# A change to a kernel

A Trainium2 kernel in raw Bass. Each change is traced through the code before it is run; then its result is given, and at the end why.

## The inputs

From the reference program:

~~~python
kernel_name = 'mk_gnn_resnorm_d4_gnn_r8_03eb74'
~~~

The reference program's inputs, by name, type and shape:

~~~text
x: float32 [1250, 1024]
src: int32 [21250]
dst: int32 [21250]
edge_type_8: int32 [21250]
L0_gnn_W: float32 [1024, 1024]
L0_gnn_b: float32 [1024]
L1_gnn_W_self0: float32 [1024, 1024]
L1_gnn_W_neigh0: float32 [1024, 1024]
L1_gnn_b0: float32 [1024]
L1_gnn_W_self1: float32 [1024, 1024]
L1_gnn_W_neigh1: float32 [1024, 1024]
L1_gnn_b1: float32 [1024]
L2_gnn_rms_w: float32 [1024]
L2_gnn_W_down: float32 [1024, 256]
L2_gnn_Wl: float32 [256, 256]
L2_gnn_Wr: float32 [256, 256]
L2_gnn_att: float32 [4, 64]
L2_gnn_W_up: float32 [256, 1024]
L3_gnn_weight: float32 [8, 1024, 1024]
L3_gnn_root: float32 [1024, 1024]
L3_gnn_bias: float32 [1024]
L3_gnn_w_gate: float32 [2048, 1024]
L3_gnn_b_gate: float32 [1024]
~~~

## The kernel

This version passes the check below. Parts that the changes do not touch are left out, as marked.

~~~python
from contextlib import ExitStack
import concourse.bass as bass
from concourse import mybir
F32 = mybir.dt.float32
F32R = mybir.dt.float32r
F16 = mybir.dt.float16
I32 = mybir.dt.int32
ALU = mybir.AluOpType
ACT = mybir.ActivationFunctionType
AX = mybir.AxisListType
N = 1250
D = 1024
NT = 10
EP = 125
ET = 170
NREL = 8
ROWS = [128] * 9 + [98]
HW = [640, 610]
HC = [[(0, 384), (384, 256)], [(0, 384), (384, 226)]]
CH = [(0, 418), (418, 416), (834, 416)]
TPAD = 1280
RPAD = 10240
LN_EPS = 1e-5
RMS_EPS = 1e-6
NEG = -3.0e38
XS = 1024.0
# ... lines 27 to 32 left out
class Queue:
# ... lines 34 to 36 left out
    def wait(self, tok):
        sem, v = tok
        if v > self.seen.get(sem, 0):
            self.seen[sem] = v
            self.items.append(lambda e: e.wait_ge(sem.h, v))
    def put(self, fn, deps, sem, k):
        last = {}
        for s, v in deps:
            last[s] = max(v, last.get(s, 0))
        for t in last.items():
            self.wait(t)
        if sem is None:
            self.items.append(fn)
            return None
        sem.n += k
        self.items.append(lambda e: fn(e).then_inc(sem.h, k))
        return (sem, sem.n)
# ... lines 54 to 56 left out
def program(nc, x, xt, src, dst, ety, w0, b0, ws0, wn0, bb0, ws1, wn1, bb1, rmsw, wdown, wl, wr, att, wup,
            wrel, root, bias, wgate, bgate, out):
    ctx = ExitStack()
    with ctx:
        def sem(name):
            return Sem(ctx.enter_context(nc.semaphore(name)))
        def at(name, shape, dt, kb):
            return nc.alloc_sbuf_tensor_at(name, shape, dt, offset=BASE + int(kb * KB))
        def dram(name, shape):
            return nc.dram_tensor(name, shape, F32, kind="Internal").ap()
        T0 = [dram(f"T0_{i}", (TPAD, N)) for i in range(3)]
        TR = dram("TR", (RPAD, N))
        EM = dram("EM", (TPAD, N * 4))
        X1 = dram("X1", (N, D))
        X2 = dram("X2", (N, D))
        HD = dram("HD", (N, D))
        ZD = dram("ZD", (N, D))
        XL = dram("XL", (N, 256))
        XR = dram("XR", (N, 256))
        PE, DV, AC, PL, SP = Queue(), Queue(), Queue(), Queue(), Queue()
        P, V, A, G = sem("P"), sem("V"), sem("A"), sem("G")
        dmas = []
        def dsem(name):
            s = sem(name)
            dmas.append(s)
            return s
        def pe(fn, *deps):
            return PE.put(fn, deps, P, 1)
        def dv(fn, *deps, chain=True):
            if chain:
                DV.wait((V, V.n))
            return DV.put(fn, deps, V, 1)
        def ac(fn, *deps):
            return AC.put(fn, deps, A, 1)
        def pl(fn, *deps):
            return PL.put(fn, deps, G, 1)
        def dma(q, s, o, i, *deps, scattered=False):
            return q.put(lambda e: e.dma_start(o, i, allow_slow_non_contiguous=scattered), deps, s, 16)
        def barrier(also=()):
            for q in (PE, DV, AC, SP):
                for s in (P, V, A, *bar_dmas, *also):
                    q.wait((s, s.n))
        banks = [ctx.enter_context(nc.psum_tensor(f"ps{i}", [128, 512], F32)) for i in range(8)]
        free = [[] for _ in range(8)]
        turn = [0]
        def bank(n=8):
            b = turn[0] % n
            turn[0] += 1
            return b, banks[b]
        def mm(b, ap, pairs, *deps):
            for t in (*free[b], *deps):
                PE.wait(t)
            n = len(pairs)
            for q, (l, r) in enumerate(pairs):
                f = (lambda e, l=l, r=r, q=q: e.matmul(ap, l, r, start=(q == 0), stop=(q == n - 1)))
                tok = PE.put(f, (), P if q == n - 1 else None, 1)
            return tok
        ident = at("ident", [128, 128], F32, 0)
        lmask = at("lmask", [128, 128], F32, 0.5)
        zero = at("zero", [128, 250], F32, 1)
        neg = at("neg", [128, 250], F32, 2)
        bc = at("bc", [128, D], F32, 3)
# ... lines 119 to 125 left out
        tt = [at(f"tt{i}", [128, 256], F32, 11.75 + i) for i in range(5)]
# ... lines 127 to 136 left out
        dinv = at("dinv", [128, 10], F32, 18.09375)
        rms = at("rms", [128, 10], F32, 18.15625)
        t10 = at("t10", [128, 10], F32, 18.21875)
        mvb = at("mvb", [128, NT, 2], F32, 18.28125)
        rsd = at("rsd", [128, NT], F32, 18.375)
        vpe = at("vpe", [128, NT], F32, 18.4375)
        nmr = at("nmr", [128, NT], F32, 18.5)
        stb = at("stb", [128, NT, 4, 6], F32, 18.5625)
        O = 19.5
        g_zero = pl(lambda e: e.memset(zero[:, :], 0.0))
        g_neg = pl(lambda e: e.memset(neg[:, :], NEG))
# ... lines 148 to 154 left out
        pl(lambda e: e.iota(trash_i[:, 1:2], pattern=[[0, 1]], base=NREL * N * N, channel_multiplier=1))
        g_const = pl(lambda e: e.memset(onesf[:, :], 1.0))
        def fill(s, table, value, r0, r1, *deps):
            n = (r1 - r0) // 128 * (table.shape[1] // 250)
            return dma(SP, s, table[r0:r1, :].rearrange("(p a) (b f) -> p (a b) f", p=128, f=250),
                       value[:, None, :].broadcast_to([128, n, 250]), *deps)
        s_e = dsem("s_e")
# ... lines 162 to 178 stand in the diff
        dv(lambda e: e.tensor_copy(onesr[:, :], onesf[:, :]), chain=False)
        dv(lambda e: e.scalar_tensor_tensor(out=key[:, 0, :], in0=ef[:, 1, :], scalar=float(N), in1=ef[:, 0, :],
                                            op0=ALU.mult, op1=ALU.add))
        dv(lambda e: e.scalar_tensor_tensor(out=key[:, 1, :], in0=ef[:, 2, :], scalar=float(N), in1=ef[:, 0, :],
                                            op0=ALU.mult, op1=ALU.add))
        t_key = dv(lambda e: e.scalar_tensor_tensor(out=key[:, 1, :], in0=key[:, 1, :], scalar=float(N),
                                                    in1=ef[:, 1, :], op0=ALU.mult, op1=ALU.add))
        t_adr = {}
        def dedupe(w, t0, n):
            for g in range(t0, t0 + n, 4):
                ts = list(range(g, min(g + 4, t0 + n)))
                b, ps = bank()
                for t in free[b]:
                    PE.wait(t)
# ... lines 193 to 195 left out
                for m, t in enumerate(ts):
                    pv = ps[0:EP, 125 * m:125 * m + 125]
                    dv(lambda e, pv=pv, t=t: e.tensor_scalar(
                        out=eqj[:, 0, :], in0=pv, scalar1=key[:, w, t:t + 1], scalar2=0.0, op0=ALU.is_equal,
                        op1=ALU.add, accum_out=cnt[:, w, t:t + 1]), tok)
                    last = dv(lambda e, pv=pv, t=t: e.scalar_tensor_tensor(
# ... lines 202 to 207 stand in the diff
                                         scalar2=-1.0, op0=ALU.subtract, op1=ALU.mult))
            dv(lambda e: e.tensor_tensor(ef[:, w, s], ef[:, w, s], dup[:, w, s], ALU.mult))
            tok = dv(lambda e: e.tensor_tensor(adr[:, w, s], ef[:, w, s], key[:, w, s], ALU.add))
# ... lines 211 to 217 stand in the diff
                out=flat, out_offset=bass.IndirectOffsetOnAxis(ap=adr[:, w, t:t + 1], axis=0),
# ... lines 219 to 231 stand in the diff
                b, ps = bank()
                tok = mm(b, ps[0:r, :], [(xin[:, k, 128 * i:128 * i + r], wt[:, k, 512 * j:512 * j + 512])
                                         for k in range(8)], t_w0)
# ... lines 235 to 264 stand in the diff
            scatter(s_tr, TR, 1, t, RPAD * N - 1, t_z1, (s_tr, s_tr.n), t_adr[1, t])
        t_tr = (s_tr, s_tr.n)
        pv = psd[:, 0:20].rearrange("p (i c) -> p i c", c=2)
        dv(lambda e: e.tensor_copy(deg[:, 0:9], pv[:, 0:9, 0]), t_d)
        free[bd] = [dv(lambda e: e.tensor_copy(deg[0:98, 9:10], pv[0:98, 9:10, 0]))]
        def rsqrt(y, v, t, deps=()):
            s = ac(lambda e: e.activation(y, v, ACT.Sqrt), (V, V.n), *deps)
            dv(lambda e: e.reciprocal(y, y), s)
            dv(lambda e: e.tensor_tensor(t, v, y, ALU.mult))
            dv(lambda e: e.tensor_tensor(t, t, y, ALU.mult))
            dv(lambda e: e.tensor_scalar(out=t, in0=t, scalar1=-0.5, scalar2=1.5, op0=ALU.mult, op1=ALU.add))
            return dv(lambda e: e.tensor_tensor(y, y, t, ALU.mult))
        def stats(i, j, v, deps):
            return dv(lambda e: e.bn_stats(stb[0:ROWS[i], i, j, :], v), *deps, chain=False)
        def aggregate(i, n):
            r = ROWS[i]
            return dv(lambda e: e.bn_aggr(mvb[0:r, i, :], stb[0:r, i, 0:n, :].rearrange("p a b -> p (a b)")))
        def rstd(i0, i1):
            dv(lambda e: e.tensor_scalar(out=vpe[:, i0:i1], in0=mvb[:, i0:i1, 1], scalar1=LN_EPS, scalar2=None, op0=ALU.add))
            rsqrt(rsd[:, i0:i1], vpe[:, i0:i1], nmr[:, i0:i1])
            return dv(lambda e: e.scalar_tensor_tensor(out=nmr[:, i0:i1], in0=mvb[:, i0:i1, 0], scalar=-1.0,
                                                       in1=rsd[:, i0:i1], op0=ALU.mult, op1=ALU.mult))
# ... lines 287 to 290 left out
        for i in range(NT):
            r = ROWS[i]
            t1 = ac(lambda e, i=i, r=r: e.mul(yhi[0:r, i, :], yraw[0:r, i, :], dis[0:r, i:i + 1]), t_dis)
            t_y.append(dv(lambda e, i=i, r=r: e.scalar_tensor_tensor(
                out=ylo[0:r, i, :], in0=yraw[0:r, i, :], scalar=dis[0:r, i:i + 1], in1=yhi[0:r, i, :].bitcast(F32),
                op0=ALU.mult, op1=ALU.subtract), t1, chain=False))
        dv(lambda e: e.tensor_scalar(out=dinv[:, 0:9], in0=dinv[:, 0:9], scalar1=1.0, scalar2=None, op0=ALU.max))
        dv(lambda e: e.tensor_scalar(out=dinv[0:98, 9:10], in0=dinv[0:98, 9:10], scalar1=1.0, scalar2=None, op0=ALU.max))
        dv(lambda e: e.reciprocal(dinv[:, 0:9], dinv[:, 0:9]))
        dv(lambda e: e.reciprocal(dinv[0:98, 9:10], dinv[0:98, 9:10]))
        xT = at("xT", [128, 8, N], F32, O)
# ... lines 302 to 308 stand in the diff
            r = ROWS[i]
            for h in range(2):
                b, ps = bank()
                for t in (*free[b], *deps):
                    PE.wait(t)
                for m in range(4):
                    k = 4 * h + m
                    f = (lambda e, k=k, m=m, ps=ps: e.transpose(
                        ps[:, 128 * m:128 * m + r], tile[0:r, 128 * k:128 * k + 128], ident[0:r, 0:r]))
                    tok = PE.put(f, (), P if m == 3 else None, 1)
                pv = ps[:, :].rearrange("p (m c) -> p m c", m=4)[:, :, 0:r]
                s = (slice(None), slice(4 * h, 4 * h + 4), slice(128 * i, 128 * i + r))
                if split:
                    t = ac(lambda e, pv=pv, s=s: e.activation(xth[s], pv, ACT.Copy), tok)
                    free[b] = [dv(lambda e, pv=pv, s=s: e.tensor_tensor(xtl[s], pv, xth[s].bitcast(F32), ALU.subtract),
                                  t, chain=False)]
# ... lines 325 to 353 stand in the diff
        for i in range(NT):
            r, a = ROWS[i], i % 4
            t_x = dma(SP, s_xr[a], zt[a][0:r, :], x[128 * i:128 * i + r, :], *used[a])
            for j in range(2):
                b, ps = bank()
                c = slice(512 * j, 512 * j + 512)
# ... lines 360 to 363 left out
                    op0=ALU.mult, op1=ALU.add), tok, t_x, chain=False)]
                stats(i, j, zt[a][0:r, c], free[b])
            aggregate(i, 2)
            t_rs = rstd(i, i + 1)
            t_n[i] = ac(lambda e, i=i, r=r, a=a: e.activation(
                zt[a][0:r, :], zt[a][0:r, :], ACT.Identity, scale=rsd[0:r, i:i + 1], bias=nmr[0:r, i:i + 1]), t_rs)
# ... lines 370 to 390 stand in the diff
        wp = [at(f"wp{i}", [128, 8, 128], F32, O + 179.5 + 4 * i) for i in range(2)]
# ... lines 392 to 399 stand in the diff
            for m in range(2):
                a = wturn[0] % 2
                wturn[0] += 1
                t0 = dma(SP, s_wp[a], wp[a][:, :, :], w[2 * q + m], *wp_used[a])
                c = slice(128 * m, 128 * m + 128)
                t1 = ac(lambda e, a=a, c=c: e.activation(wb[n][:, 0, :, c], wp[a][:, :, :], ACT.Copy), t0, *wb_used[n])
                t2 = dv(lambda e, a=a, c=c: e.tensor_tensor(wb[n][:, 1, :, c], wp[a][:, :, :],
                                                            wb[n][:, 0, :, c].bitcast(F32), ALU.subtract), t1, chain=False)
                wp_used[a] = [t2]
            return t2
        def three(i, n):
# ... lines 411 to 532 stand in the diff
            b, ps = bank()
# ... lines 534 to 542 stand in the diff
        def logits(z, tmp, tgt, m, xa, xb, *deps):
            pr = z.shape[0]
            dv(lambda e: e.tensor_tensor(z, xa, xb, ALU.add), *deps, chain=False)
            dv(lambda e: e.scalar_tensor_tensor(out=tmp.rearrange("p m f -> p (m f)"), in0=z.rearrange("p m f -> p (m f)"),
                                                scalar=0.2, in1=z.rearrange("p m f -> p (m f)"), op0=ALU.mult,
                                                op1=ALU.max))
# ... lines 549 to 553 left out
        s_ed = dsem("s_ed")
# ... lines 555 to 563 left out
        s_g = [dsem(f"s_g{i}") for i in range(2)]
        s_sc = dsem("s_sc")
        t_ee = {}
        used = [[], []]
# ... lines 568 to 573 left out
        for t in range(ET):
# ... lines 575 to 580 left out
            if m == NB - 1:
                last = logits(gl[a][:, :, :], gr[a][:, :, :],
# ... lines 583 to 588 left out
                put_logits(t - LAG)
        for t in range(ET - LAG, ET):
            put_logits(t)
        t_sc = (s_sc, s_sc.n)
        for k in range(NT):
            rk = ROWS[k]
# ... lines 595 to 601 stand in the diff
        NPT = 11
        pt = [at(f"pt{i}", [128, 4, 128], F32, O + 128 + 2 * i) for i in range(NPT)]
        gn = at("gn", [128, NT, 256], F32, O + 160.25)
        gT = at("gT", [128, 2, N], F32, O + 170.25)
        wu = at("wu", [128, 2, D], F32, O + 180.25)
        mx = at("mx", [128, 2, 4], F32, O + 69.5)
        rd = at("rd", [128, 2, 4], F32, O + 69.5625)
        s_eb = [dsem(f"s_eb{i}") for i in range(2)]
        t_wu = dma(SP, s_wd, wu[:, :, :], wup.rearrange("(k p) n -> p k n", p=128))
        t_exp, t_eb, eb_used, t_max = {}, {}, [[], []], {}
        pt_used = [[] for _ in range(NPT)]
        pb_used = [[] for _ in range(6)]
        pturn = [0]
        parts_of, t_sum, t_gn = {}, {}, {}
        def load_logits(i):
# ... lines 617 to 631 stand in the diff
            r, s = ROWS[i], (4 * i + h) % 6
            parts_of[i, h] = []
            for g in range(3):
                ks = list(range(4 * g, min(4 * g + 4, NT)))
                b, ps = bank(6)
                for t in (*free[b], t_exp[i, h]):
                    PE.wait(t)
# ... lines 639 to 644 left out
                for kk, rk in ([(ks, 128)] if g < 2 else [(ks[0:1], 128), (ks[1:2], 98)]):
                    m0 = kk[0] - ks[0]
                    pv = ps[0:rk, :].rearrange("p (m c) -> p m c", m=4)[:, m0:m0 + len(kk), 0:r]
                    last = dv(lambda e, n=n, kk=kk, rk=rk, m0=m0, pv=pv: e.tensor_tensor(
# ... lines 649 to 654 left out
        def weighted_sum(i, h):
            r, b = ROWS[i], 6 + i % 2
            prs = parts_of[i, h]
            tok = mm(b, banks[b][0:r, 65 * h:65 * h + 65],
                     [(pt[n][0:ROWS[k], m, 0:r], xlx[0:ROWS[k], k, h, :]) for n, k, m, _ in prs], prs[-1][3])
            for n, _, _, _ in prs:
                pt_used[n] = [tok]
            t_sum[i] = tok
        def normalise(i):
            r, a, b = ROWS[i], i % 2, 6 + i % 2
            pv = banks[b][0:r, 0:260].rearrange("p (h c) -> p h c", h=4)
# ... lines 666 to 672 left out
        def turn_back(i):
            r = ROWS[i]
            b, ps = bank(6)
            for t in (*free[b], t_gn[i]):
                PE.wait(t)
            for k in range(2):
                f = (lambda e, k=k: e.transpose(
                    ps[:, 128 * k:128 * k + r], gn[0:r, i, 128 * k:128 * k + 128], ident[0:r, 0:r]))
                tok = PE.put(f, (), P if k == 1 else None, 1)
            free[b] = [ac(lambda e: e.activation(
# ... lines 683 to 689 stand in the diff
        for g, (i, h) in enumerate(heads):
            turn_over(i, h)
            if g + 2 < len(heads):
                i2, h2 = heads[g + 2]
# ... lines 694 to 707 stand in the diff
        t_gT = (A, A.n)
        z3 = [at(f"z3{i}", [128, D], F32, O + 4 * i) for i in range(NT)]
        s_2l = dsem("s_2l")
        t_2l = [dma(SP, s_2l, z3[i][0:ROWS[i], :], X2[128 * i:128 * i + ROWS[i], :], *eb_used[0],
                    *(eb_used[1] if i > 3 else ())) for i in range(NT)][-1]
        bar_dmas = [*s_eb, s_wd]
        barrier()
# ... lines 715 to 726 left out
        s_ar = [dsem(f"s_ar{i}") for i in range(4)]
        s_wq = [dsem(f"s_wq{i}") for i in range(3)]
        s_br = dsem("s_br")
# ... lines 730 to 735 left out
        def load_counts(n, k):
            (h, rel), q, rk = halves[n], (NT * n + k) % 4, ROWS[k]
            w = HW[h]
            t0 = dma(SP, s_ar[q], ar[q][0:rk, 0:w], TR[rel * N + 128 * k:rel * N + 128 * k + rk, 640 * h:640 * h + w],
# ... lines 740 to 765 left out
        for i in range(NT):
            r = ROWS[i]
            for j in range(2):
# ... lines 769 to 771 left out
                free[b] = [dv(lambda e, r=r, i=i, c=c, ps=ps: e.tensor_tensor(z3[i][0:r, c], ps[0:r, :], z3[i][0:r, c], ALU.add),
                              tok, t_2l, chain=False)]
# ... lines 774 to 776 left out
            if i in (4, 9):
                t_rs = rstd(i - 4, i + 1)
                for q in range(i - 4, i + 1):
                    r = ROWS[q]
                    t1 = ac(lambda e, r=r, q=q: e.activation(z3[q][0:r, :], z3[q][0:r, :], ACT.Identity,
# ... lines 782 to 859 left out
        on = [at(f"on{i}", [128, D], F32, O + 80 + 4 * i) for i in range(5)]
        s_out = dsem("s_out")
# ... lines 862 to 871 left out
        for h in range(2):
            tiles = [[5 * h, 5 * h + 1, 5 * h + 2], [5 * h + 3, 5 * h + 4]]
            for f in range(8):
                for c, (o0, cn) in enumerate(HC[h]):
                    b, ps = bank()
                    for t in free[b]:
                        PE.wait(t)
# ... lines 879 to 889 left out
            def gate(o, c, c0, o0, cn, b, ps, tok):
# ... lines 891 to 893 left out
                for t in free[bx]:
                    PE.wait(t)
# ... lines 896 to 899 left out
                t2 = dv(lambda e: e.scalar_tensor_tensor(
# ... lines 901 to 916 left out
            for m, i in enumerate(range(5 * h, 5 * h + 5)):
                r = ROWS[i]
                for j in range(2):
                    b, ps = bank()
                    for t in (*free[b], t_r):
                        PE.wait(t)
# ... lines 923 to 943 left out
        for s in dmas:
            SP.wait((s, s.n))
# ... lines 946 to 963 left out
        dv(lambda e, i=i: e.tensor_tensor(zg[0:r, i, :].rearrange("p (h d) -> p h d", h=4), xlx[0:r, i, :, 0:64],
                                          xrn[0:r, i, :].rearrange("p (h d) -> p h d", h=4), ALU.add), dep)
        dv(lambda e, i=i: e.scalar_tensor_tensor(out=zh[0:r, i, :], in0=zg[0:r, i, :], scalar=0.2, in1=zg[0:r, i, :],
                                                 op0=ALU.mult, op1=ALU.max))
        dv(lambda e, i=i: e.tensor_tensor(zg[0:r, i, :], zh[0:r, i, :], atb[0:r, :], ALU.mult))
# ... lines 969 to 975 left out
def kernel(**inputs):
# ... lines 977 to 981 left out
    for name in _INS:
# ... lines 983 to 990 left out
        args.append(nc.dram_tensor(f"in_{name}", a.shape, mybir.dt.from_np(a.dtype), kind="ExternalInput").ap())
    args.append(nc.dram_tensor("out_0", (N, D), F32, kind="ExternalOutput").ap())
# ... lines 993 to 995 left out
~~~

## The check

Each version is built for the chip and then run in the instruction-level simulator with its race detector on. The run must end, and the outputs must be finite and agree with the reference within bounds. A version can fail by a data race, a semaphore race, a deadlock, NaN or inf, wrong values, a read of memory that it has not written, or a refusal by the build. The simulator fills memory that was never written with NaN and refuses most reads of bytes that still belong to an earlier tile. The race detector takes semaphore waits and drains, with what follows from them, as order. Queue order serves between TensorE's matmuls and transposes, except in the row-tile case below; on another engine it does not order a compute instruction's write after an earlier compute instruction's read, whatever the distance. It also counts as data races, when nothing orders them, two engines on one PSUM bank and 32-partition quadrant, reads included; two matmuls from different row tiles of one tiling mode into one bank and quadrant; and two Pool instructions in which different Q7 cores both read or both write the same 16 partitions, the cores being counted from each operand's start partition. A wait on an engine's compute instruction covers its earlier compute instructions. Most reads of SBUF or PSUM bytes last written under another tensor's name are refused, padding included.

## Change 1, to the kernel above

~~~diff
--- before.py
+++ after.py
@@ -162,17 +162,19 @@
         for n, a in enumerate((src, dst, ety)):
             t_e = dma(SP, s_e, ei[:, n, :], a.rearrange("(p t) -> p t", t=ET))
         s_z0 = [dsem(f"s_z0{i}") for i in range(3)]
-        t_z0 = [fill(s_z0[i], T0[i], zero, 0, TPAD, g_zero) for i in range(3)]
+        t_z0 = []
+        for i in range(3):
+            t_z0.append(fill(s_z0[i], T0[i], zero, 0, TPAD, *(t_z0[-1:] or [g_zero])))
         s_w0 = dsem("s_w0")
-        xin = at("xin", [128, 8, N], F32, O + 80)
-        wt = at("wt", [128, 8, D], F32, O + 137)
-        dma(SP, s_w0, xin[:, :, :], xt)
+        wt = at("wt", [128, 8, D], F32, O + 40)
+        xin = at("xin", [128, 8, N], F32, O + 72)
+        dma(SP, s_w0, xin[:, :, :], xt, t_z0[2])
         t_w0 = dma(SP, s_w0, wt[:, :, :], w0)
         s_bc = dsem("s_bc")
         t_b = dma(SP, s_bc, bc[:, :], b0.rearrange("(a n) -> a n", a=1).broadcast_to([128, D]))
         s_z1 = dsem("s_z1")
-        for c in range(3):
-            fill(s_z1, TR, zero, 1280 * c, 1280 * c + 1280)
+        for c in range(4):
+            fill(s_z1, TR, zero, 1280 * c, 1280 * c + 1280, t_w0)
         t_ef = dv(lambda e: e.tensor_copy(ef[:, :, :], ei[:, :, :]), t_e)
         dv(lambda e: e.tensor_copy(trash[:, :], trash_i[:, :]), g_const, chain=False)
         dv(lambda e: e.tensor_copy(ident16[:, :], ident[:, :]), chain=False)
@@ -202,6 +204,7 @@
                         out=eqj[:, 1, :], in0=pv, scalar=key[:, w, t:t + 1], in1=lmask[0:EP, 0:125],
                         op0=ALU.is_equal, op1=ALU.mult, accum_out=dup[:, w, t:t + 1]))
                 free[b] = [last]
+                yield
             s = slice(t0, t0 + n)
             dv(lambda e: e.tensor_scalar(out=dup[:, w, s], in0=dup[:, w, s], scalar1=1.0, scalar2=None, op0=ALU.min))
             dv(lambda e: e.tensor_scalar(out=ef[:, w, s], in0=key[:, w, s], scalar1=trash[0:EP, w:w + 1],
@@ -211,7 +214,8 @@
             for t in range(t0, t0 + n):
                 t_adr[w, t] = tok
         for q in range(10):
-            dedupe(0, 17 * q, 17)
+            for _ in dedupe(0, 17 * q, 17):
+                pass
         def scatter(s, table, w, t, bound, *deps):
             flat = table.rearrange("a b -> (a b)").rearrange("(c d) -> c d", d=1)
             return PL.put(lambda e: e.indirect_dma_start(
@@ -219,13 +223,15 @@
                 in_=cnt[:, w, t:t + 1], in_offset=None, bounds_check=bound, oob_is_err=True, compute_op=ALU.add),
                 deps, s, 16)
         s_t0 = [dsem(f"s_t0{i}") for i in range(3)]
-        for t in range(ET):
-            s = s_t0[t % 3]
-            scatter(s, T0[t % 3], 0, t, TPAD * N - 1, t_z0[t % 3], (s, s.n), t_adr[0, t])
+        order = ([0] * 9 + [0, 1] * 9 + [1, 2, 0] * ET)[:ET]
+        for t, n in enumerate(order):
+            s = s_t0[n]
+            scatter(s, T0[n], 0, t, TPAD * N - 1, t_z0[n], (s, s.n), t_adr[0, t])
         t_t0 = [(s, s.n) for s in s_t0]
         bar_dmas = []
         yraw = at("yraw", [128, NT, D], F32, O)
         t_ones = dv(lambda e: e.memset(mvb[:, :, :], 1.0), chain=False)
+        more = (None for q in range(5) for _ in dedupe(1, 34 * q, 34))
         for i in range(NT):
             r = ROWS[i]
             for j in range(2):
@@ -235,30 +241,34 @@
                 free[b] = [dv(lambda e, i=i, j=j, r=r, ps=ps: e.tensor_tensor(
                     yraw[0:r, i, 512 * j:512 * j + 512], ps[0:r, :], bc[0:r, 512 * j:512 * j + 512], ALU.add),
                     tok, t_b, chain=False)]
-        for q in range(5):
-            dedupe(1, 34 * q, 34)
+                for _ in range(2):
+                    next(more, None)
+        for _ in more:
+            pass
         bp = at("bp", [128, NT, N], F32R, O + 137)
-        slab = [[at(f"slab{a}{i}", [128, N], F32, O + 40 + 5 * (3 * a + i)) for i in range(3)] for a in range(2)]
-        s_sl = [[dsem(f"s_sl{a}{i}") for i in range(3)] for a in range(2)]
-        used = [[], []]
+        slab = [at(f"slab{i}", [128, N], F32, O + 111.5 + 5 * i) for i in range(5)]
+        s_sl = [dsem(f"s_sl{i}") for i in range(5)]
+        used = [[] for _ in range(5)]
         bd, psd = bank()
         t_ones = dv(lambda e: e.memset(deg[:, :], 1.0))
         for k in range(NT):
-            r, a = ROWS[k], k % 2
-            toks = [dma(SP, s_sl[a][n], slab[a][n][0:r, :], T0[n][128 * k:128 * k + r, :], t_t0[n], *used[a])
-                    for n in range(3)]
-            t0 = dv(lambda e, a=a, r=r: e.tensor_tensor(slab[a][0][0:r, :], slab[a][0][0:r, :], slab[a][1][0:r, :], ALU.add),
-                    *toks, chain=False)
-            t1 = dv(lambda e, a=a, r=r, k=k: e.scalar_tensor_tensor(
-                out=bp[0:r, k, :], in0=slab[a][0][0:r, :], scalar=1.0, in1=slab[a][2][0:r, :], op0=ALU.mult, op1=ALU.add,
-                accum_out=dinv[0:r, k:k + 1]), t0, t_ones, chain=False)
-            used[a] = [t1]
+            r = ROWS[k]
+            sl = [(3 * k + n) % 5 for n in range(3)]
+            toks = [dma(SP, s_sl[a], slab[a][0:r, :], T0[n][128 * k:128 * k + r, :], t_t0[n], *used[a])
+                    for n, a in enumerate(sl)]
+            t0 = dv(lambda e, sl=sl, r=r: e.tensor_tensor(slab[sl[0]][0:r, :], slab[sl[0]][0:r, :], slab[sl[1]][0:r, :],
+                                                          ALU.add), *toks[0:2], chain=False)
+            t1 = dv(lambda e, sl=sl, r=r, k=k: e.scalar_tensor_tensor(
+                out=bp[0:r, k, :], in0=slab[sl[0]][0:r, :], scalar=1.0, in1=slab[sl[2]][0:r, :], op0=ALU.mult,
+                op1=ALU.add, accum_out=dinv[0:r, k:k + 1]), t0, toks[2], t_ones, chain=False)
+            used[sl[1]] = [t0]
+            used[sl[0]] = used[sl[2]] = [t1]
             t_bp = dv(lambda e, r=r, k=k: e.tensor_tensor(
                 bp[0:r, k, 128 * k:128 * k + r], bp[0:r, k, 128 * k:128 * k + r].bitcast(F32), ident[0:r, 0:r], ALU.add))
         for i in range(NT):
             t_d = mm(bd, psd[0:ROWS[i], 2 * i:2 * i + 2],
                      [(bp[0:ROWS[k], k, 128 * i:128 * i + ROWS[i]], onesr[0:ROWS[k], :]) for k in range(NT)], t_bp)
-        for c in range(3, 8):
+        for c in range(4, 8):
             t_z1 = fill(s_z1, TR, zero, 1280 * c, 1280 * c + 1280)
         s_tr = dsem("s_tr")
         for t in range(ET):
@@ -302,7 +312,7 @@
         xtl = at("xtl", [128, 8, N], F32R, O)
         xth = at("xth", [128, 8, N], F32R, O + 39.25)
         am = at("am", [128, NT, N], F32R, O + 78.5)
-        zt = [at(f"zt{i}", [128, D], F32, O + 121 + 4 * i) for i in range(4)]
+        zt = [at(f"zt{i}", [128, D], F32, kb) for i, kb in enumerate((3, 11.75, O + 128, O + 132))]
         s_xr = [dsem(f"s_xr{i}") for i in range(4)]
         s_xo = [dsem(f"s_xo{i}") for i in range(4)]
         def transpose_rows(i, tile, deps, split):
@@ -325,29 +335,31 @@
                 else:
                     free[b] = [ac(lambda e, pv=pv, s=s: e.activation(xT[s], pv, ACT.Copy), tok)]
             return tok
-        def turn_counts(k):
-            rk = ROWS[k]
+        def turn_counts(d):
+            r = ROWS[d]
             for g in range(3):
                 b, ps = bank()
-                ds = list(range(4 * g, min(4 * g + 4, NT)))
+                ks = list(range(4 * g, min(4 * g + 4, NT)))
                 for t in free[b]:
                     PE.wait(t)
-                for m, d in enumerate(ds):
-                    f = (lambda e, m=m, d=d, ps=ps: e.transpose(
-                        ps[0:rk, 128 * m:128 * m + ROWS[d]],
-                        bp[0:ROWS[d], d, 128 * k:128 * k + rk].bitcast(F32), ident[0:ROWS[d], 0:ROWS[d]]))
-                    tok = PE.put(f, (), P if d == ds[-1] else None, 1)
-                w = sum(ROWS[d] for d in ds)
-                o = am[0:rk, k, 512 * g:512 * g + w]
-                later = [t for u in used for t in u] if k >= 8 else []
-                if g == k // 4:
-                    t = dv(lambda e, ps=ps, o=o, w=w: e.tensor_copy(o, ps[0:rk, 0:w]), tok, *later, chain=False)
-                    free[b] = [t]
-                    blk = am[0:rk, k, 128 * k:128 * k + rk]
-                    dv(lambda e: e.tensor_tensor(blk, blk.bitcast(F32), ident[0:rk, 0:rk], ALU.subtract), t, chain=False)
-                else:
-                    free[b] = [ac(lambda e, ps=ps, o=o, w=w: e.activation(o, ps[0:rk, 0:w], ACT.Copy), tok, *later)]
-        used = [[] for _ in range(4)]
+                for m, k in enumerate(ks):
+                    f = (lambda e, m=m, k=k, ps=ps: e.transpose(
+                        ps[0:ROWS[k], 128 * m:128 * m + r], bp[0:r, d, 128 * k:128 * k + ROWS[k]].bitcast(F32),
+                        ident[0:r, 0:r]))
+                    tok = PE.put(f, (), P if k == ks[-1] else None, 1)
+                for k0, n, rk in ((4 * g, 4, 128),) if g < 2 else ((8, 1, 128), (9, 1, 98)):
+                    pv = ps[0:rk, :].rearrange("p (m c) -> p m c", m=4)[:, k0 - 4 * g:k0 - 4 * g + n, 0:r]
+                    o = am[0:rk, k0:k0 + n, 128 * d:128 * d + r]
+                    if g == 1:
+                        t = dv(lambda e, pv=pv, o=o: e.tensor_copy(o, pv), tok, chain=False)
+                    else:
+                        t = ac(lambda e, pv=pv, o=o: e.activation(o, pv, ACT.Copy), tok)
+                    if k0 <= d < k0 + n:
+                        blk = am[0:r, d, 128 * d:128 * d + r]
+                        dv(lambda e: e.tensor_tensor(blk, blk.bitcast(F32), ident[0:r, 0:r], ALU.subtract), t, chain=False)
+                free[b] = [t]
+            return tok
+        used = [[t_bp] for _ in range(4)]
         t_n = {}
         def turn_x1(i):
             used[i % 4].append(transpose_rows(i, zt[i % 4], [t_n[i]], i >= 8))
@@ -370,21 +382,11 @@
             used[a] = [dma(AC, s_xo[a], X1[128 * i:128 * i + r, :], zt[a][0:r, :], t_n[i])]
             if i > 0:
                 turn_x1(i - 1)
-        for k in range(8):
-            turn_counts(k)
-            t1 = ac(lambda e, k=k: e.activation(xth[:, k, 0:1024], xT[:, k, 0:1024], ACT.Copy), (P, P.n))
-            dv(lambda e, k=k: e.tensor_tensor(xtl[:, k, 0:1024], xT[:, k, 0:1024], xth[:, k, 0:1024].bitcast(F32),
-                                              ALU.subtract), t1, chain=False)
-            if k == 4:
-                turn_x1(9)
-        turn_counts(8)
-        turn_counts(9)
-        t_xt = (V, V.n)
-        s_em = dsem("s_em")
-        for c in range(2):
-            t_em = fill(s_em, EM, neg, 640 * c, 640 * c + 640, g_neg)
-        bar_dmas = [*s_xr, *s_xo]
-        barrier()
+        t_bp_read = {}
+        turn_x1(9)
+        for d in (8, 9, 2, 3, 4, 5, 6, 7, 0, 1):
+            t_bp_read[d] = turn_counts(d)
+        t_x1 = (P, P.n)
         hhi = at("hhi", [128, NT, 256], F32R, O + 127.5)
         hlo = at("hlo", [128, NT, 256], F32R, O + 137.5)
         wb = [at(f"wb{i}", [128, 2, 8, 256], F32R, O + 147.5 + 16 * i) for i in range(2)]
@@ -392,8 +394,8 @@
         s_wp = [dsem(f"s_wp{i}") for i in range(2)]
         s_ho = [dsem(f"s_ho{i}") for i in range(5)]
         s_tx = [dsem(f"s_tx{i}") for i in range(5)]
-        wp_used = [[], []]
-        wb_used = [[], []]
+        wp_used = [[t_bp_read[9]], [t_bp_read[9]]]
+        wb_used = [[t_bp_read[5]], [t_bp_read[7]]]
         tt_used = [[] for _ in range(5)]
         wturn, tturn = [0], [0]
         def load_w(w, q, n):
@@ -411,122 +413,171 @@
             s = slice(128 * i, 128 * i + ROWS[i])
             return [p for k in range(8) for p in ((xth[:, k, s], wb[n][:, 0, k, :]), (xth[:, k, s], wb[n][:, 1, k, :]),
                                                   (xtl[:, k, s], wb[n][:, 0, k, :]))]
-        def sage(ws, wn, bias_v, dest, inner, first):
-            t_b = dma(SP, s_bc, bc[:, :], bias_v.rearrange("(a n) -> a n", a=1).broadcast_to([128, D]))
-            t_n, t_s = first
+        def sage(ws, wn, t_n, ready, finish):
+            t_xi = {0: ready(0)}
             for q in range(4):
-                cq = slice(256 * q, 256 * q + 256)
                 for i in range(NT):
                     r = ROWS[i]
+                    if q == 0 and i + 1 < NT:
+                        t_xi[i + 1] = ready(i + 1)
                     b, ps = bank()
-                    tok = mm(b, ps[0:r, 0:256], three(i, 0), t_n)
+                    tok = mm(b, ps[0:r, 0:256], three(i, 0), *t_n, *t_xi[i])
                     t1 = ac(lambda e, i=i, r=r, ps=ps: e.activation(hhi[0:r, i, :], ps[0:r, 0:256], ACT.Copy), tok)
                     t_h = dv(lambda e, i=i, r=r, ps=ps: e.tensor_tensor(
                         hlo[0:r, i, :], ps[0:r, 0:256], hhi[0:r, i, :].bitcast(F32), ALU.subtract), t1, chain=False)
                     free[b] = [t_h]
+                    if q == 0 and i == 8:
+                        t_s = [load_w(ws, 0, 1)]
                 wb_used[0] = [tok]
                 for i in range(NT):
-                    r, a = ROWS[i], tturn[0] % 5
-                    tturn[0] += 1
+                    r = ROWS[i]
                     b, ps = bank()
-                    mm(b, ps[0:r, 0:256], three(i, 1), t_s)
+                    mm(b, ps[0:r, 0:256], three(i, 1), *t_s)
                     tok = mm(b, ps[0:r, 256:512], [(am[0:ROWS[k], k, 128 * i:128 * i + r], h[0:ROWS[k], k, :])
-                                                   for k in range(NT) for h in (hhi, hlo)], t_h)
-                    if inner:
-                        t0 = dv(lambda e, r=r, a=a, cq=cq, ps=ps: e.tensor_tensor(
-                            tt[a][0:r, :], ps[0:r, 0:256], bc[0:r, cq], ALU.add), tok, t_b, *tt_used[a], chain=False)
-                    else:
-                        t_x = dma(SP, s_tx[a], tt[a][0:r, :], X1[128 * i:128 * i + r, cq], *tt_used[a])
-                        t0 = dv(lambda e, r=r, a=a, cq=cq, ps=ps: e.tensor_tensor(
-                            tt[a][0:r, :], tt[a][0:r, :], bc[0:r, cq], ALU.add), t_x, t_b, chain=False)
-                        t0 = dv(lambda e, r=r, a=a, ps=ps: e.tensor_tensor(
-                            tt[a][0:r, :], tt[a][0:r, :], ps[0:r, 0:256], ALU.add), tok, t0, chain=False)
-                    last = dv(lambda e, i=i, r=r, a=a, ps=ps: e.scalar_tensor_tensor(
-                        out=tt[a][0:r, :], in0=ps[0:r, 256:512], scalar=dinv[0:r, i:i + 1], in1=tt[a][0:r, :],
-                        op0=ALU.mult, op1=ALU.add), t0, chain=False)
-                    free[b] = [last]
-                    if inner:
-                        last = ac(lambda e, r=r, a=a: e.activation(tt[a][0:r, :], tt[a][0:r, :], ACT.Relu), last)
-                    else:
-                        stats(i, q, tt[a][0:r, :], (last,))
-                    tt_used[a] = [dma(AC, s_ho[a], dest[128 * i:128 * i + r, cq], tt[a][0:r, :], last), (V, V.n)]
+                                                   for k in range(NT) for h in (hhi, hlo)], t_h, (A, t_am_a), (V, t_am_v))
+                    wb_used[1] = [tok]
+                    free[b] = [finish(q, i, r, ps, tok)]
                     if i == 3 and q < 3:
-                        t_n = load_w(wn, q + 1, 0)
-                wb_used[1] = [tok]
+                        t_n = [load_w(wn, q + 1, 0)]
                 if q < 3:
-                    t_s = load_w(ws, q + 1, 1)
-        bar_dmas = [*s_wp, *s_ho, s_bc]
-        sage(ws0, wn0, bb0, HD, True, (load_w(wn0, 0, 0), load_w(ws0, 0, 1)))
-        barrier()
-        lt = [at(f"lt{i}", [128, D], F32, O + 127.5 + 4 * i) for i in range(5)]
-        s_lt = [dsem(f"s_lt{i}") for i in range(5)]
-        used = [[] for _ in range(5)]
-        first = (load_w(wn1, 0, 0), load_w(ws1, 0, 1))
-        for i in range(NT):
-            r, a = ROWS[i], i % 5
-            t_l = dma(SP, s_lt[a], lt[a][0:r, :], HD[128 * i:128 * i + r, :], *used[a])
-            used[a] = [transpose_rows(i, lt[a], [t_l], True)]
-        bar_dmas = [*s_lt]
-        barrier()
-        bar_dmas = [*s_wp, *s_ho, *s_tx, s_bc]
-        sage(ws1, wn1, bb1, ZD, False, first)
-        for i in range(NT):
-            aggregate(i, 4)
-        t_rs = rstd(0, NT)
-        dv(lambda e: e.tensor_tensor(t10[:, :], rsd[:, :], rsd[:, :], ALU.mult))
-        dv(lambda e: e.tensor_tensor(t10[:, :], t10[:, :], mvb[:, :, 1], ALU.mult))
-        dv(lambda e: e.tensor_scalar(out=vpe[:, :], in0=t10[:, :], scalar1=RMS_EPS, scalar2=None, op0=ALU.add))
-        t_rms = rsqrt(rms[:, :], vpe[:, :], t10[:, :])
-        barrier()
+                    t_s = [load_w(ws, q + 1, 1)]
+        def load_bias(v, *deps):
+            return dma(SP, s_bc, bc[:, :], v.rearrange("(a n) -> a n", a=1).broadcast_to([128, D]), *deps)
+        t_am_a, t_am_v = A.n, V.n
+        first = [load_w(wn0, 0, 0)]
+        stores = [(s, s.n) for s in s_xo]
+        for q in (DV, AC, SP):
+            for t in stores:
+                q.wait(t)
+        t_b = load_bias(bb0, t_x1)
+        s_em = dsem("s_em")
+        for c in range(2):
+            t_em = fill(s_em, EM, neg, 640 * c, 640 * c + 640, g_neg)
+        def split_x1(i):
+            if i >= 8:
+                return [(A, t_am_a), (V, t_am_v)]
+            s = (slice(None), slice(None), slice(128 * i, 128 * i + 128))
+            t = ac(lambda e: e.activation(xth[s], xT[s], ACT.Copy))
+            return [dv(lambda e: e.tensor_tensor(xtl[s], xT[s], xth[s].bitcast(F32), ALU.subtract), t, chain=False)]
+        t_hd = {}
+        def finish_inner(q, i, r, ps, tok):
+            a = tturn[0] % 5
+            tturn[0] += 1
+            cq = slice(256 * q, 256 * q + 256)
+            t = dv(lambda e: e.tensor_tensor(tt[a][0:r, :], ps[0:r, 0:256], bc[0:r, cq], ALU.add),
+                   tok, t_b, *tt_used[a], chain=False)
+            last = dv(lambda e: e.scalar_tensor_tensor(
+                out=tt[a][0:r, :], in0=ps[0:r, 256:512], scalar=dinv[0:r, i:i + 1], in1=tt[a][0:r, :],
+                op0=ALU.mult, op1=ALU.add), t, chain=False)
+            t = ac(lambda e: e.activation(tt[a][0:r, :], tt[a][0:r, :], ACT.Relu), last)
+            t_st = dma(AC, s_ho[a], HD[128 * i:128 * i + r, cq], tt[a][0:r, :], t)
+            t_hd.setdefault(i, []).append(t_st)
+            tt_used[a] = [t_st]
+            return last
+        sage(ws0, wn0, first, split_x1, finish_inner)
+        NL = 4
+        lt = [at(f"lt{i}", [128, D], F32, O + 163.5 + 4 * i) for i in range(NL)]
+        s_lt = [dsem(f"s_lt{i}") for i in range(NL)]
+        lt_used = [[(P, P.n)] for _ in range(NL)]
+        t_lt = {}
+        def load_h(i):
+            r, a = ROWS[i], i % NL
+            t_lt[i] = dma(SP, s_lt[a], lt[a][0:r, :], HD[128 * i:128 * i + r, :], *lt_used[a], *t_hd[i])
+        first = [load_w(wn1, 0, 0)]
+        t_b = load_bias(bb1, (V, V.n))
+        for i in range(NL):
+            load_h(i)
+        def turn_h(i):
+            lt_used[i % NL] = wb_used[1] = [transpose_rows(i, lt[i % NL], [t_lt[i]], True)]
+            if i + NL < NT:
+                load_h(i + NL)
+            return [(A, A.n), (V, V.n)]
+        zl = [at(f"zl{i}", [128, D], F32, kb) for i, kb in enumerate(
+            (11.75, O + 147.5, O + 151.5, O + 155.5, O + 159.5, O + 179.5, O + 183.5))]
+        NZ = len(zl)
+        s_zl = [dsem(f"s_zl{i}") for i in range(NZ)]
+        s_x2 = [dsem(f"s_x2{i}") for i in range(NZ)]
+        t_zl, t_x2, z_rows = {}, {}, {}
+        t3 = [at("t31", [128, 256], F32, 1), at("t32", [128, 256], F32, 2), tt[4]]
+        def finish_outer(q, i, r, ps, tok):
+            cq = slice(256 * q, 256 * q + 256)
+            if q == 3 and i == 0:
+                slots = [*tt_used[0], *tt_used[1], *tt_used[2], *tt_used[3]], *[wb_used[0]] * 4, *[wp_used[0] + wp_used[1]] * 2
+                for m in range(NZ):
+                    rm = ROWS[m]
+                    dma(SP, s_zl[m], zl[m][0:rm, 0:768], ZD[128 * m:128 * m + rm, 0:768], *slots[m], *z_rows[m])
+                    t_zl[m] = dma(SP, s_zl[m], zl[m][0:rm, 768:1024], X1[128 * m:128 * m + rm, 768:1024])
+            kept = q == 3 and i < NZ
+            if kept:
+                o, t_x = zl[i][0:r, 768:1024], t_zl[i]
+            else:
+                a = tturn[0] % 5 if q < 3 else i - NZ + 2
+                tturn[0] += 1
+                o = (tt[a] if q < 3 else t3[i - NZ])[0:r, :]
+                t_x = dma(SP, s_tx[a], o, X1[128 * i:128 * i + r, cq], *tt_used[a], *((t_em,) if q == 3 else ()))
+            t = dv(lambda e: e.tensor_tensor(o, o, bc[0:r, cq], ALU.add), t_x, t_b, chain=False)
+            t = dv(lambda e: e.tensor_tensor(o, o, ps[0:r, 0:256], ALU.add), tok, t, chain=False)
+            last = dv(lambda e: e.scalar_tensor_tensor(out=o, in0=ps[0:r, 256:512], scalar=dinv[0:r, i:i + 1], in1=o,
+                                                       op0=ALU.mult, op1=ALU.add), t, chain=False)
+            t = stats(i, q, o, (last,))
+            if not kept:
+                z_rows.setdefault(i, []).append(dma(AC, s_ho[a], ZD[128 * i:128 * i + r, cq], o, last))
+                tt_used[a] = [z_rows[i][-1], t]
+            if q == 3:
+                aggregate(i, 4)
+                t_rs[i] = rstd(i, i + 1)
+                if kept:
+                    norm_x2(i, ())
+            return last
+        def norm_x2(i, t):
+            r, a = ROWS[i], i % NZ
+            t_x2[i] = ac(lambda e: e.activation(zl[a][0:r, :], zl[a][0:r, :], ACT.Identity, scale=rsd[0:r, i:i + 1],
+                                                bias=nmr[0:r, i:i + 1]), t_rs[i], *t)
+            t_st[i] = dma(AC, s_x2[a], X2[128 * i:128 * i + r, :], zl[a][0:r, :], t_x2[i])
+        t_rs, t_st = {}, {}
         wd = at("wd", [128, 8, 256], F32, O + 127.5)
         wlr = at("wlr", [128, 2, 2, 256], F32, O + 135.5)
-        xd = at("xd", [128, 2, N], F32, O + 140)
+        xd = at("xd", [128, 2, N], F32, O + 40)
         xlx = at("xlx", [128, NT, 4, 65], F32, O + 150)
         xrn = at("xrn", [128, NT, 256], F32, O + 160.25)
         atb = at("atb", [128, 256], F32, O + 171)
         zg = at("zg", [128, NT, 256], F32, O)
         zh = at("zh", [128, NT, 256], F32, O + 10)
         ed = at("ed", [128, NT, 4], F32, O + 20)
-        zl = [at(f"zl{i}", [128, D], F32, O + 40 + 4 * i) for i in range(5)]
-        xn = [at(f"xn{i}", [128, D], F32, O + 60 + 4 * i) for i in range(4)]
-        s_zl = [dsem(f"s_zl{i}") for i in range(5)]
-        s_x2 = [dsem(f"s_x2{i}") for i in range(5)]
         s_wd = dsem("s_wd")
-        used = [[] for _ in range(5)]
-        xn_used = [[] for _ in range(4)]
-        def load_z(i):
-            r, a = ROWS[i], i % 5
-            return dma(SP, s_zl[a], zl[a][0:r, :], ZD[128 * i:128 * i + r, :], *used[a])
-        t_z = [load_z(i) for i in range(5)]
+        sage(ws1, wn1, first, turn_h, finish_outer)
+        t_l1 = (P, P.n)
         dma(SP, s_wd, rw[:, :], rmsw.rearrange("(k p) -> p k", p=128), scattered=True)
-        dma(SP, s_wd, wd[:, :, :], wdown.rearrange("(k p) n -> p k n", p=128))
+        dma(SP, s_wd, wd[:, :, :], wdown.rearrange("(k p) n -> p k n", p=128), t_l1)
         dma(SP, s_wd, wlr[:, 0, :, :], wl.rearrange("(k p) n -> p k n", p=128))
         dma(SP, s_wd, wlr[:, 1, :, :], wr.rearrange("(k p) n -> p k n", p=128))
         t_wd = dma(SP, s_wd, atb[:, :],
-                   att.rearrange("h d -> (h d)").rearrange("(a n) -> a n", a=1).broadcast_to([128, 256]))
-        for i in range(NT):
-            r, a, m = ROWS[i], i % 5, i % 4
-            t_n = dv(lambda e, i=i, a=a, r=r: e.tensor_scalar(
-                out=zl[a][0:r, :], in0=zl[a][0:r, :], scalar1=mvb[0:r, i, 0:1], scalar2=rsd[0:r, i:i + 1],
-                op0=ALU.subtract, op1=ALU.mult), t_z[i], t_rms, chain=False)
-            t_s = ac(lambda e, i=i, a=a, m=m, r=r: e.mul(xn[m][0:r, :], zl[a][0:r, :], rms[0:r, i:i + 1]),
-                     t_n, t_rms, *xn_used[m])
-            used[a] = [dma(AC, s_x2[a], X2[128 * i:128 * i + r, :], zl[a][0:r, :], t_n), t_s]
-            xn_used[m] = [transpose_rows(i, xn[m], [t_s], False)]
-            if i + 5 < NT:
-                t_z.append(load_z(i + 5))
-        t_xt = (A, A.n)
+                   att.rearrange("h d -> (h d)").rearrange("(a n) -> a n", a=1).broadcast_to([128, 256]), t_l1)
+        dv(lambda e: e.tensor_tensor(t10[:, :], rsd[:, :], rsd[:, :], ALU.mult))
+        dv(lambda e: e.tensor_tensor(t10[:, :], t10[:, :], mvb[:, :, 1], ALU.mult))
+        dv(lambda e: e.tensor_scalar(out=vpe[:, :], in0=t10[:, :], scalar1=RMS_EPS, scalar2=None, op0=ALU.add))
+        t_rms = rsqrt(rms[:, :], vpe[:, :], t10[:, :])
         t_wd2 = dv(lambda e: e.tensor_tensor(wd[:, :, :], wd[:, :, :], rw[:, :, None].broadcast_to([128, 8, 256]), ALU.mult),
                    t_wd)
-        for o in range(2):
-            for c0, cn in CH:
-                b, ps = bank()
-                tok = mm(b, ps[:, 0:cn], [(wd[:, k, 128 * o:128 * o + 128], xT[:, k, c0:c0 + cn]) for k in range(8)],
-                         t_wd2, t_xt)
-                free[b] = [ac(lambda e, o=o, c0=c0, cn=cn, ps=ps: e.activation(
-                    xd[:, o, c0:c0 + cn], ps[:, 0:cn], ACT.Copy), tok)]
+        for i in range(NT):
+            t_p = transpose_rows(i, zl[i % NZ], [t_x2[i]], False)
+            n = i + NZ
+            if n < NT:
+                r, a = ROWS[n], n % NZ
+                t = dma(SP, s_zl[a], zl[a][0:r, :], ZD[128 * n:128 * n + r, :], t_p, t_st[i], *z_rows[n])
+                norm_x2(n, (t,))
+            if i in (3, 6, 9):
+                c0, cn = CH[i // 3 - 1]
+                t_xt = (A, A.n)
+                for o in range(2):
+                    b, ps = bank()
+                    tok = mm(b, ps[:, 0:cn], [(wd[:, k, 128 * o:128 * o + 128], xT[:, k, c0:c0 + cn]) for k in range(8)],
+                             t_wd2, t_xt)
+                    free[b] = [ac(lambda e, o=o, c0=c0, cn=cn, ps=ps: e.activation(
+                        xd[:, o, c0:c0 + cn], ps[:, 0:cn], ACT.Copy), tok)]
         t_xd = (A, A.n)
-        t_on = dv(lambda e: e.memset(xlx[:, :, :, 64:65], 1.0))
+        t_kept = [t_st[i] for i in range(NT)]
+        t_on = dv(lambda e: e.memset(xlx[:, :, :, 64:65], 1.0), t_p, *t_kept)
         s_xl = dsem("s_xl")
         for i in range(NT):
             r = ROWS[i]
@@ -534,9 +585,12 @@
             for w in range(2):
                 tok = mm(b, ps[0:r, 256 * w:256 * w + 256],
                          [(xd[:, k, 128 * i:128 * i + r], wlr[:, w, k, :]) for k in range(2)], t_xd, t_wd)
-            dv(lambda e, i=i, r=r, ps=ps: e.tensor_copy(
-                xlx[0:r, i, :, 0:64], ps[0:r, 0:256].rearrange("p (h d) -> p h d", h=4)), tok, chain=False)
-            t0 = dv(lambda e, i=i, r=r, ps=ps: e.tensor_copy(xrn[0:r, i, :], ps[0:r, 256:512]), chain=False)
+            dv(lambda e, i=i, r=r, ps=ps: e.tensor_scalar(
+                out=xlx[0:r, i, :, 0:64], in0=ps[0:r, 0:256].rearrange("p (h d) -> p h d", h=4), scalar1=rms[0:r, i:i + 1],
+                scalar2=None, op0=ALU.mult), tok, chain=False)
+            t0 = dv(lambda e, i=i, r=r, ps=ps: e.tensor_scalar(
+                out=xrn[0:r, i, :], in0=ps[0:r, 256:512], scalar1=rms[0:r, i:i + 1], scalar2=None, op0=ALU.mult),
+                chain=False)
             free[b] = [t0]
             dma(AC, s_xl, XL[128 * i:128 * i + r, :].rearrange("p (h d) -> p h d", h=4), xlx[0:r, i, :, 0:64], t0)
             t_xl = dma(AC, s_xl, XR[128 * i:128 * i + r, :], xrn[0:r, i, :], t0)
@@ -595,7 +649,7 @@
             blk = (lambda k=k, rk=rk: am[0:rk, k, 128 * k:128 * k + rk])
             t_am = dv(lambda e, blk=blk, rk=rk: e.tensor_tensor(blk(), blk().bitcast(F32), ident[0:rk, 0:rk],
                                                                 ALU.add), chain=False)
-        bar_dmas = [s_wd, s_xl, s_ed, *s_g, *s_zl, *s_x2]
+        bar_dmas = [s_wd, s_xl, s_ed, *s_g]
         barrier()
         eb = [at(f"eb{i}", [128, N, 4], F32, O + 19.75 * i) for i in range(2)]
         pb = [at(f"pb{i}", [128, N], F32, O + 40 + 4.90625 * i) for i in range(6)]
@@ -617,15 +671,15 @@
             r, a = ROWS[i], i % 2
             t_eb[i] = dma(SP, s_eb[a], eb[a][0:r, :, :], EM[128 * i:128 * i + r, :].rearrange("p (s h) -> p s h", h=4),
                           t_sc, *eb_used[a])
-        def maxima(i):
+        def maxima(i, h):
             r, a = ROWS[i], i % 2
-            t_max[i] = dv(lambda e: e.tensor_reduce(
-                out=mx[0:r, a, :], in_=eb[a][0:r, :, :].rearrange("p s h -> p h s"), axis=AX.X, op=ALU.max, negate=True),
+            t_max[i, h] = dv(lambda e: e.tensor_reduce(
+                out=mx[0:r, a, h:h + 1], in_=eb[a][0:r, :, h], axis=AX.X, op=ALU.max, negate=True),
                 t_eb[i], *eb_used[a], chain=False)
         def exponentials(i, h):
             r, a, n = ROWS[i], i % 2, (4 * i + h) % 6
             t_exp[i, h] = ac(lambda e: e.activation(pb[n][0:r, :], eb[a][0:r, :, h], ACT.Exp, bias=mx[0:r, a, h:h + 1]),
-                             t_max[i], *pb_used[n])
+                             t_max[i, h], *pb_used[n])
             if h == 3:
                 eb_used[a] = [t_exp[i, h]]
         def turn_over(i, h):
@@ -683,7 +737,8 @@
                 gT[:, :, 128 * i:128 * i + r], ps[:, 0:256].rearrange("p (k c) -> p k c", k=2)[:, :, 0:r], ACT.Copy), tok)]
         load_logits(0)
         load_logits(1)
-        maxima(0)
+        for h in range(4):
+            maxima(0, h)
         exponentials(0, 0)
         exponentials(0, 1)
         heads = [(i, h) for i in range(NT) for h in range(4)]
@@ -694,14 +749,15 @@
                 exponentials(i2, h2)
                 if h2 == 3 and i2 + 2 < NT:
                     load_logits(i2 + 2)
-            if h == 0 and i + 1 < NT:
-                maxima(i + 1)
-            if g > 0:
-                weighted_sum(*heads[g - 1])
-            if h == 1 and i > 0:
+            if i + 1 < NT:
+                maxima(i + 1, h)
+            if g > 1:
+                weighted_sum(*heads[g - 2])
+            if h == 2 and i > 0:
                 normalise(i - 1)
             if h == 3 and i > 0:
                 turn_back(i - 1)
+        weighted_sum(NT - 1, 2)
         weighted_sum(NT - 1, 3)
         normalise(NT - 1)
         turn_back(NT - 1)
~~~

### Trace

1. Hunks in order.
- T0 fills are chained. `wt` moves to O+40, `xin` to O+72, and four TR fills wait on `t_w0`.
- `dedupe` becomes a generator. The T0 scatter order changes. The relation dedupe interleaves with the yraw matmuls.
- Slabs become a five-slot ring at O+111.5. TR fills 4..7 stay late.
- `zt` moves to kb 3, kb 11.75, O+128 and O+132. `turn_counts` works per d. The barrier is removed.
- `sage` takes `ready` and `finish` callbacks. `lt` has four slots at O+163.5. `zl` has seven slots over tt, wb0 and wp. `t31`/`t32` sit at kb 1 and 2. `xd` moves to O+40.
- rms is applied after the projection. `bar_dmas` drops s_zl and s_x2. Maxima are per head, and weighted sums lag by two.

2. Early space. wt is 32 KiB, O+40..72. xin is 40000 B, O+72..111.07. Slabs of 5000 B end at O+136.4. bp is 50000 B, O+137..185.83. yraw ends at O+40. These printed buffers are disjoint. Offsets of the dedupe temporaries are left out.

3. Is dedupe still complete? 34 tiles in fours give 9 yields, times 5 is 45. The matmul loop takes 40 and `for _ in more` takes the rest. Each call has its own frame, and the DV operations chain by default, so `eqj` is safe. The T0 scatter keeps `t_z0[n]` and `(s, s.n)`; any split of 170 tiles sums the same.

4. Slab ring: k=0 uses 0,1,2; k=1 uses 3,4,0; k=2 uses 1,2,3; k=9 uses 2,3,4. Slot 0 at k=1 waits for t1 of k=0. Slot 1 is only read by t0, and `used[sl[1]] = [t0]` says so. `toks[2]` now goes to t1. Closed.

5. zt[0] lies over bc. `used = [[t_bp] ...]` puts its first load after the DV bias additions. The bb0 load waits for `t_x1`, and SP has waited for the X1 stores. zt[1] over tt is covered by the same store waits and by the PE token.

6. turn_counts(d): the transpose of bp[d, k block] lands at `am[0:rk, k0:k0+n, 128*d:...]`, the right block. For d=9, g=2 takes k=8 and then k=9, and the diagonal subtraction waits on the second copy. `blk` is set once per call. bp row 5 spans about O+161.4..166.3 and row 2 starts at O+146.8. wb0 waits for `t_bp_read[5]`, with d=2..5 read in order; wb1 waits for [7], wp for [9]. All rows are covered.

7. `split_x1` has an ACT read of xT with no dependency. Does ACT know its own writes landed? Thirty bank uses in turn_counts made PE wait on the A tokens of the xT copies. ACT then waited on later P tokens, and that chain orders it. DV overwrites the same bytes as xtl only after the ACT read `t`.

8. Second sage: lt overlays wb1. Its first loads wait `(P, P.n)` and `*t_hd[i]`. ready(9) runs before `load_w(ws, 0, 1)` at i == 8, so `wb_used[1]` holds the last transpose. Every wait names a token already emitted, so no cycle forms.

9. finish_outer at q == 3, i == 0. `slots` has seven entries: tt users for zl0, wb_used[0] for zl1..4, wp users for zl5..6. z_rows[m] holds three stores. The DV waits `t_zl`, and ACT waits `t_rs`, which implies it. stb column 3 is written before aggregate. This holds.

10. Next the rows that are not kept, i=7,8,9: a=2,3,4, with tensors t31, t32, tt[4]. t31 covers kb 1..2, exactly where `zero` (1000 B) lies; t32 covers `neg`. The load is `dma(SP, s_tx[a], o, X1[...], *tt_used[a], t_em)`. For t32, `t_em` means the EM fills have finished reading neg. For t31, who shows that the readers of `zero` have finished? T0 fills: s_z0 is waited by the fill chain. TR fills 0..7 signal only s_z1. `t_z1` is passed only to the TR scatters on PL, and their token s_tr is passed to nothing printed before this load. `tt_used[2]` gives s_ho and V. No wait by SP, DV, ACT or PE carries s_z1.

11. Does issue order close it? The TR fills and the t31 load are both issued from SP, and `t_em` is a later fill on SP. The Trainium skill's DMA page says completion is not FIFO per issuing engine; it does allow that, within one queue of one SDMA engine, a later completion implies earlier reads finished. On silicon with both fills spread over 16 engines that makes the overwrite probably harmless. The check counts semaphore waits and drains, and a wait on s_em is not a wait on s_z1. Thus the read of `zero` by TR fills 4..7 and the write through t31 at q=3, i=7 stay unordered.

12. Final X2 loop. For n=7..9, zl[a] waits `t_p, t_st[i], *z_rows[n]`. Chunks need tiles up to 3, 6 and 9: 418≤512, 834≤896, 1250. wd, wlr and atb wait `t_l1`. The xlx memset waits t_p and all X2 stores, so DV carries them into the later barrier and the X2 reload is ordered. xd over xth is written after PE finished with xth. rms scales rows after two linear maps, the same value; t_rms is covered by the chained t_wd2.

13. Attention. maxima(i+1,0) is issued at (i,0) and its exponential at (i,2); (i+1,3) is issued at (i,3) and used at (i+1,1). The mx overwrite waits eb_used. With lag two, nine pt slots are outstanding of 11; the newest reused belongs to head g-3, whose sum was issued at g-1. normalise(i-1) comes at h == 2, after weighted_sum(i-1,3) at h == 1. Banks 6 and 7 alternate.

14. Weighing. Arithmetic, shapes, rings and emission order hold on the printed lines. The one open access is t31 over `zero`: t_em protects neg only, and s_z1 reaches no queue but PL. Should the detector credit same-queue DMA order, or an unseen line wait on s_z1, the version would pass. The forecast is a data race between a TR zero fill and the X1 load into t31.

Verdict before the run: it fails with a data race (chance of passing: 42 in 100).

### Result

The version passed the check.

## Why change 1 passed

A near version failed with a data race:

~~~text
RaceCondition: Single-core race (core 0)
WRITE(xd_124) without proper synchronization with prior op READ(zl1_114) that updates s_x21 to 32, but this WRITE only waited on s_x21 >= 16. The prior op is SDMA packets on HWDGE queue of Activation (qActDynamicHW) engines 0,1,2,3,4,5,6,7,8,9,10,11,12,13,14,15 (#91 on engine 0).
Prior Instruction I-31540 : ACT DMACopy wait:S[A]>=285 out=[dt.float32@X2_set+1048576:[[1024, 128], [1, 1024]]] in=[dt.float32@zl1_114_set:[[1024, 128], [1, 1024]]] queue=qActDynamicHW mode=Copy oob_is_err=True cce_op=AluOpType.bypass single_packet=False ant_dge_precooked=True  update:S[s_x21]+=16
[cut]
~~~

From that version to this one:

~~~diff
--- before.py
+++ after.py
@@ -538,5 +538,5 @@
         wd = at("wd", [128, 8, 256], F32, O + 127.5)
         wlr = at("wlr", [128, 2, 2, 256], F32, O + 135.5)
-        xd = at("xd", [128, 2, N], F32, O + 140)
+        xd = at("xd", [128, 2, N], F32, O + 40)
         xlx = at("xlx", [128, NT, 4, 65], F32, O + 150)
         xrn = at("xrn", [128, NT, 256], F32, O + 160.25)
~~~

The easiest place to break is the placement of `xd`. It takes 2 × 1250 × 4 = 10000 B.

In the near version, at `O + 140`, it ended at about O+149.77 and overlapped `zl1`, which occupies O+147.5 to O+151.5. The message names ACT's store of `zl1` to X2 at element 1048576, which is row 1024, so tile 8. `norm_x2(8, ...)` issues it at i=1. The `xd` copies begin at i=3 and had waited only for `s_x21 >= 16`, the store of tile 1. Issuing a DMA from ACT does not make a later ACT write wait for it to finish reading.

At `O + 40`, `xd` ends at about O+49.77. That is above `xT` (ends O+39.07) and clear of every `zl` slot. It lies over `xth`, whose last readers are the second `sage` matmuls. Each `xd` copy waits for the token of a later matmul, which covers them.

The later tenant `xlx`, at O+150, does overlap `zl` slots. Its memset names `t_p, *t_kept`, and `t_kept` holds all ten store tokens.

The deciding rule comes from the check and the message: a compute write over the source of a DMA issued from ACT or SP needs a semaphore wait that covers the earlier DMA's read.

On a chip. No chip run of this version is shown, and a pass in the simulator leaves that open.

The trace in hindsight. Step 11 went wrong. It rested on "a wait on s_em is not a wait on s_z1" and so left `t31` over `zero` open.

The EM fills are issued from SP after every TR fill, and both fill patterns lead with 128 partitions, so all 16 engines carry each. The DMA page says that, within one queue of one engine, a completed later descriptor means the earlier ones have finished reading. The hazard here is a read of `zero` before an overwrite, so `t_em` covers it. The check counts what follows from a wait as order, and this is likely how it cleared the pair; the message's `#91 on engine 0` suggests that it tracks ring positions.

Step 11 cited that guarantee and then called it only "probably harmless". The passing version therefore does not have this second fault.

Step 12 checked `xd` against `xth` but never against the `zl` slots whose stores were in flight. Its conclusion was right; it only left unsaid that `xd` at `O + 40` is clear of those slots.

To carry over. When a buffer is laid over the source of DMA stores, compare byte ranges and require tokens that cover every one of those stores before the write. For a source that DMAs only read, a wait on a later DMA covers the earlier reads if both use the same queue and the same engines.
